# A change to a kernel

A Trainium2 kernel in raw Bass. Each change is traced through the code before it is run; then its result is given, and at the end why.

## The inputs

From the reference program:

~~~python
kernel_name = 'mk_seq_postln_d2_jaxref_r4_7ae0bc'
~~~

The reference program's inputs, by name, type and shape:

~~~text
L0_attn_x: float32 [2, 1024, 512]
L0_attn_cos: float32 [1024, 32]
L0_attn_sin: float32 [1024, 32]
L0_attn_Wq: float32 [512, 512]
L0_attn_Wk: float32 [512, 512]
L0_attn_Wv: float32 [512, 512]
L0_attn_Wo: float32 [512, 512]
L0_ffn_gate_up_packed: int32 [2816, 64]
L0_ffn_gate_up_scales: float16 [4, 2816]
L0_ffn_down_packed: int32 [512, 176]
L0_ffn_down_scales: float16 [11, 512]
L1_attn_Wq: float32 [32, 512]
L1_attn_Wk: float32 [32, 512]
L1_attn_Wog: float32 [512, 512]
L1_attn_Wig: float32 [512, 512]
L1_attn_Wo: float32 [512, 512]
L1_attn_g_norm_w: float32 [512]
L1_ffn_router_weight: float32 [512]
L1_ffn_router_bias: float32 [1]
L1_ffn_w1: float32 [512, 2048]
L1_ffn_b1: float32 [2048]
L1_ffn_w2: float32 [2048, 512]
L1_ffn_b2: float32 [512]
~~~

## The kernel

This version passes the check below. Parts that the changes do not touch are left out, as marked.

~~~python
from contextlib import ExitStack
import concourse.bass as bass
from concourse import mybir
F32 = mybir.dt.float32
F32R = mybir.dt.float32r
F16 = mybir.dt.float16
I32 = mybir.dt.int32
U16 = mybir.dt.uint16
ALU = mybir.AluOpType
ACT = mybir.ActivationFunctionType
AX = mybir.AxisListType
ds = bass.ds
P = 128
NB = 2
T = 1024
C = 512
KC = C // P
BLK = 512
TB = BLK // P
NBLK = NB * T // BLK
HEADS = 16
DH = C // HEADS
HG = P // DH
# ... lines 24 to 27 left out
DN_SLOTS = 8
SIGN_AND_MAGNITUDE = -0x72000000
FP16_UNBIAS = 16384.0
def three_products(pe, out, lh, ll, rh, rl, first, last):
    pe.matmul(out, lh, rh, start=first, stop=False)
    pe.matmul(out, ll, rh, start=False, stop=False)
    return pe.matmul(out, lh, rl, start=False, stop=last)
# ... lines 35 to 50 left out
class Constants:
    def __init__(self, nc, ctx):
        def sb(name, shape, dt=F32):
            return ctx.enter_context(nc.sbuf_tensor(name, shape, dt))
        self.ident = sb("ident", [P, P])
        self.ones = sb("ones", [P, P])
        self.before = sb("before", [P, P])
        self.head_mask = sb("head_mask", [P, P])
# ... lines 59 to 62 left out
        self.steps = ctx.enter_context(nc.semaphore("const_steps"))
        self.ready = ctx.enter_context(nc.semaphore("const_ready"))
    def make_ones(self, pool):
        pool.memset(self.ones[:, :], 1.0).then_inc(self.steps, 1)
        pool.wait_ge(self.steps, 1)
    def make(self, pool):
        k = 1
        def done(ins):
            nonlocal k
            k += 1
            ins.then_inc(self.steps, 1)
            pool.wait_ge(self.steps, k)
# ... lines 75 to 92 left out
        pool.affine_select(out=v, in_=v, compare_op=ALU.is_ge, fill=0.0, base=DH - 1,
                           pattern=[[DH, HG], [0, DH]], channel_multiplier=-1).then_inc(self.ready, 1)
class Carried:
    def __init__(self, nc, ctx):
# ... lines 97 to 99 left out
        ctx.enter_context(nc.sbuf_tensor("arena", [P, size // 4], F32))
        self.ps = ctx.enter_context(nc.psum_tensor("ps", [P, 8, 512], F32))
        put = self.put
        self.x = [put(f"x{n}", [P, TB, C], 8 * n) for n in range(NBLK)]
        self.xt_hi = [put(f"xt_hi{i}", [P, KC, BLK], 32 + 16 * i, F32R) for i in range(2)]
        self.xt_lo = [put(f"xt_lo{i}", [P, KC, BLK], 40 + 16 * i, F32R) for i in range(2)]
        self.xt_raw = [put(f"xt_raw{i}", [P, KC, BLK], 40 + 16 * i) for i in range(2)]
# ... lines 107 to 116 left out
    def put(self, name, shape, at, dt=F32):
        return self.nc.alloc_sbuf_tensor_at(name, shape, dt, offset=self.at + int(at * 1024))
def linear_attention(nc, x_in, xT, wT, gu_packed, gu_scales, dn_packed, dn_scales, dn_parts, carried, const):
    ctx, sems = ExitStack(), []
    with ctx:
        def sb(name, shape, dt=F32):
            return ctx.enter_context(nc.sbuf_tensor(name, shape, dt))
        def sem(name):
            sems.append(nc.alloc_semaphore(name))
            return sems[-1]
        put = carried.put
        x, xt_hi, xt_lo, xt_raw = carried.x, carried.xt_hi, carried.xt_lo, carried.xt_raw
        gu_val, dn_val, gu_scale, shift = carried.gu_val, carried.dn_val, carried.gu_scale, carried.shift
# ... lines 130 to 137 stand in the diff
        q_at = [[184, 96], [184, 116]]
        q_hi_at = [[20, 192], [108, 192]]
# ... lines 140 to 145 left out
        kv = [put(f"a_kv{b}", [P, KC, P], q_at[b][1]) for b in range(NB)]
        kvt_hi = [put(f"a_kvt_hi{b}", [P, KC, P], q_at[b][1] + 2, F32R) for b in range(NB)]
        kvt_lo = [put(f"a_kvt_lo{b}", [P, KC, P], q_at[b][1] + 4, F32R) for b in range(NB)]
        k_sum = [put(f"a_k_sum{b}", [P, KC, PAD + P // SEL], (28.25, 148)[b]) for b in range(NB)]
# ... lines 150 to 152 left out
                                                for i, name in enumerate(("all", "hi", "lo")))
        SLOTS_A = 6
# ... lines 155 to 162 stand in the diff
        st = [sb(f"a_st{i}", [P, 6]) for i in range(3)]
        mv = [sb(f"a_mv{i}", [P, 2]) for i in range(3)] + [carried.last_mv]
        off = [sb(f"a_off{i}", [P, 1]) for i in range(2)]
        filler = sb("a_filler", [P, 1])
# ... lines 167 to 177 stand in the diff
            return 2 if b == NB - 1 and t == NT - 2 else t % 2
# ... lines 179 to 185 stand in the diff
        s_xt = [sem(f"a_xt_loaded{n}") for n in range(NBLK)]
        s_xth = sem("a_xt_hi_done")
        s_xtl = sem("a_xt_lo_done")
        s_x2l = sem("a_third_xt_lo_done")
# ... lines 190 to 197 left out
        s_dss = sem("a_dn_scale_parts_stored")
        s_pk = [sem(f"a_packed_loaded{i}") for i in range(len(nib_at))]
# ... lines 200 to 221 stand in the diff
        s_mh = sem("a_merged_hi_done")
        s_ml = sem("a_merged_lo_done")
# ... lines 224 to 230 left out
        s_r = sem("a_residual_added")
# ... lines 232 to 241 left out
        NGU = 2 * IT
        NCHUNK = NGU + DN_SLOTS
        def nib_slot(n):
            return n % SLOTS_A if n < LATE_CHUNK else 4 + (n - LATE_CHUNK) % SLOTS_B
# ... lines 246 to 249 left out
        def _(sp):
            def packed(n):
                i = nib_slot(n)
                held = use_of_slot(n)[1]
                if held is not None:
                    sp.wait_ge(s_v, held + 1)
                elif n >= LATE_CHUNK:
                    sp.wait_ge(s_y, NT)
                if n < NGU:
                    for kk in range(KC):
                        sp.dma_start(nib[i][:, kk * P:(kk + 1) * P], gu_packed[:, kk, n * P:(n + 1) * P].unsqueeze(1)
                                     .to_broadcast([P // NIB, NIB, P])).then_inc(s_pk[i], 16)
                else:
# ... lines 263 to 268 stand in the diff
                first, last = TB * n + tiles[0], TB * n + tiles[-1] + 1
# ... lines 270 to 278 stand in the diff
            packed(2)
            sp.dma_start(w_raw[WQ][:, :, :], wT[WQ]).then_inc(s_w[0], 16)
            for n in range(3, 6):
                packed(n)
            sp.dma_start(w_raw[WO][:, :, :], wT[WO]).then_inc(s_w[1], 16)
# ... lines 284 to 291 stand in the diff
            packed(LATE_CHUNK)
            packed(LATE_CHUNK + 1)
            sp.wait_ge(s_v, LATE_CHUNK)
            rows_of(1, range(TB), s_xr[1])
            sp.wait_ge(s_q, KC)
# ... lines 297 to 306 stand in the diff
            rows_of(3, range(TB - 1, TB), s_xr3)
            sp.wait_ge(s_dss, 32)
            sp.wait_ge(s_xr3, 16)
        @block.scalar
        def _(act):
            def x_high(n):
# ... lines 313 to 315 left out
                act.activation(xt_hi[n % 2][:, :, :], xt_raw[n % 2][:, :, :], ACT.Copy).then_inc(s_xth, 1)
            def weight_high(i):
                act.wait_ge(s_w[i - WQ], 16)
                act.activation(w_hi[i][:, :, :], w_raw[i][:, :, :], ACT.Copy).then_inc(s_wh[i], 1)
            def values(n):
                act.wait_ge(s_n2, n + 1)
                if n >= LATE_CHUNK:
                    act.wait_ge(s_y, NT)
                out = gu_val[:, n, :, :].rearrange("p k o -> p (k o)") if n < NGU else dn_val[:, n - NGU, :]
# ... lines 325 to 355 stand in the diff
                act.wait_ge(s_m, KC * b + g + 1)
                act.activation(m_hi[b][g][:, :], ps[:, GROUP + g, :], ACT.Copy).then_inc(s_mh, 1)
            def query_high(b, h, g):
                act.wait_ge(s_qs, 2 * KC * b + KC * h + g + 1)
                act.activation(q_hi[b][h][:, g, :], q[b][h][:, g, :], ACT.Copy).then_inc(s_qh, 1)
            def normalise(b, t):
                i = NT * b + t
                r = x[2 * b + t // TB][:, t % TB, :]
                act.wait_ge(s_shf, i + 1)
                act.activation(r, r, ACT.Identity, bias=off[i % 2][:, :], scale=rstd[t % 2][:, :]).then_inc(s_out, 1)
# ... lines 366 to 378 stand in the diff
                for n in range(NT):
                    if b and n == 0:
# ... lines 381 to 387 stand in the diff
                        elif n == 1:
                            weight_high(WQ)
                        elif n == 3:
                            weight_high(WO)
                        elif n == 5:
                            act.wait_ge(s_gs, 16)
                            act.activation(gu_scale[:, :, :], gu_scale16[:, :, :], ACT.Copy).then_inc(s_gsc, 1)
                    elif n == 0:
# ... lines 396 to 413 stand in the diff
                if b:
# ... lines 415 to 417 left out
                query_exp(b, 1, 2)
# ... lines 419 to 421 left out
                query_exp(b, 1, 3)
# ... lines 423 to 426 left out
                for g in range(KC):
# ... lines 428 to 433 stand in the diff
            def done(ins):
# ... lines 435 to 438 left out
            def x_low(n):
                dve.wait_ge(s_xth, n)
                dve.tensor_tensor(xt_lo[n % 2][:, :, :], xt_raw[n % 2][:, :, :], xt_hi[n % 2][:, :, :].bitcast(F32),
                                  ALU.subtract).then_inc(s_xtl, 1)
            def weight_low(i):
                dve.wait_ge(s_wh[i], 1)
                dve.tensor_tensor(w_lo[i][:, :, :], w_raw[i][:, :, :], w_hi[i][:, :, :].bitcast(F32), ALU.subtract).then_inc(s_wl[i], 1)
# ... lines 446 to 451 left out
            def keys(b, n):
# ... lines 453 to 485 stand in the diff
            def inverse(b, h):
                dve.wait_ge(s_z, 2 * b + h + 1)
                dve.wait_ge(s_bc, 2 * b + h)
                done(dve.tensor_scalar(inv[b][:, :], ps[:, SMALL, 0:P], 1e-6, None, ALU.add))
                dve.reciprocal(inv[b][:, :], inv[b][:, :]).then_inc(s_zi, 1)
            def normalised(b, h, g):
                dve.wait_ge(s_bc, 2 * b + h + 1)
                dve.tensor_tensor(q[b][h][:, g, :], ps[:, GROUP + g, :], q[b][h][:, g, :], ALU.mult).then_inc(s_qs, 1)
            def query_low(b, h, g):
                dve.wait_ge(s_qh, 2 * KC * b + KC * h + g + 1)
                dve.tensor_tensor(q_lo[b][h][:, g, :], q[b][h][:, g, :], q_hi[b][h][:, g, :].bitcast(F32), ALU.subtract).then_inc(s_ql, 1)
            def rows_low(c):
                dve.wait_ge(s_fh, c + 1)
                dve.tensor_tensor(xt_lo[0][:, c, :], ps[:, ROWS_T, :], xt_hi[0][:, c, :].bitcast(F32), ALU.subtract).then_inc(s_fl, 1)
            def residual(b, t):
                i = NT * b + t
# ... lines 502 to 505 left out
                dve.tensor_tensor(r, ps[:, Y_BANK[b][t], :], r, ALU.add).then_inc(s_r, 1)
            def statistics(b, t):
                i = NT * b + t
                n, u = 2 * b + t // TB, t % TB
                dve.wait_ge(s_r, i + 1)
# ... lines 511 to 515 left out
                dve.tensor_scalar(var[t % 2][:, :], mv[mv_of(b, t)][:, 1:2], LN_EPS, None, ALU.add).then_inc(s_var, 1)
# ... lines 517 to 546 stand in the diff
                        elif n == 2:
                            weight_low(WQ)
                        elif n == 4:
                            weight_low(WO)
                        elif n == 6:
# ... lines 552 to 555 left out
                            dve.tensor_tensor(dn_scale_lo[:, :], dn_scale16[:, :], dn_scale_hi[:, :], ALU.subtract).then_inc(s_dsp, 1)
                    elif n == 1:
# ... lines 558 to 574 stand in the diff
                queries(b, 1, 1)
# ... lines 576 to 582 left out
                queries(b, 1, 2)
# ... lines 584 to 588 left out
                queries(b, 1, 3)
# ... lines 590 to 607 left out
            finish(1, 6)
# ... lines 609 to 616 stand in the diff
            v = sel[:, :, :].rearrange("p c (h e) -> p c h e", e=DH)
            for g in range(KC):
                pool.wait_ge(s_sel, g + 1)
                pool.affine_select(out=v, in_=v, compare_op=ALU.not_equal, fill=1.0, base=-g * P // KC,
                                   pattern=[[-SEL, TB], [-1, HG], [0, DH]], channel_multiplier=1).then_inc(s_sel, 1)
# ... lines 622 to 628 stand in the diff
                b, t = divmod(i, NT)
                scale = rstd[rstd_of(b, t)]
                pool.wait_ge(s_out, max(0, i - 1))
                pool.tensor_tensor(scale[:, :], var[i % 2][:, :], const.minus_half[:, 0:1], ALU.pow).then_inc(s_rstd, 1)
                if i < NB * NT - 2:
                    pool.wait_ge(s_rstd, i + 1)
                    pool.tensor_scalar(off[i % 2][:, :], mv[t % 3][:, 0:1], scale[:, :], -1.0, ALU.mult, ALU.mult).then_inc(s_shf, 1)
        @block.tensor
        def _(pe):
            def warm_up(count):
# ... lines 639 to 666 stand in the diff
                        pe.matmul(ps[:, k_bank(0, n), :], xt_hi[0][:, c, n * P:(n + 1) * P], w_hi[WK][:, c, :], start=c == 0, stop=False)
                    pe.wait_ge(s_x0l, c + 1)
                    for n in range(TB):
# ... lines 670 to 712 stand in the diff
                pe.wait_ge(s_ks, b + 1)
                pe.wait_ge(s_qr, 2 * KC * b + KC * (h + 1))
                if h == 0:
                    pe.wait_ge(s_kvl, b + 1)
                else:
                    pe.wait_ge(s_zi, 2 * b + 1)
                for t in range(TB):
                    for g in range(KC):
                        ins = pe.matmul(ps[g * DH:(g + 1) * DH, SMALL, 0:P], k_sum[b][:, g, PAD - SEL * t:PAD - SEL * t + DH],
                                        q[b][h][:, g, t * P:(t + 1) * P], start=(t == 0), stop=(t == TB - 1), skip_group_check=True)
                ins.then_inc(s_z, 1)
            def spread(b, h):
# ... lines 725 to 730 left out
                for t in range(TB):
                    for g in range(KC):
                        d = slice(g * DH, (g + 1) * DH)
                        ins = pe.matmul(ps[:, GROUP + g, t * P:(t + 1) * P], sel[d, t, :], inv[b][d, :], start=True, stop=True)
                ins.then_inc(s_bc, 1)
            def project_out(b, t):
# ... lines 737 to 743 left out
                elif t == 1 - b:
                    pe.wait_ge(s_qr, 2 * KC * b + KC + 3)
                elif t == 2:
                    pe.wait_ge(s_qr, 2 * KC * (b + 1))
                elif t == 3:
                    pe.wait_ge(s_zi, 2 * b + 2)
                else:
                    pe.wait_ge(s_r, NT * b + t - 3)
                for c in range(KC):
# ... lines 753 to 755 left out
                    ins = three_products(pe, ps[:, Y_BANK[b][t], :], q_hi[b][h][:, c, lhs], q_lo[b][h][:, c, lhs],
                                         m_hi[b][c][:, :], m_lo[b][c][:, :], c == 0, c == KC - 1)
                ins.then_inc(s_y, 1)
            def transpose_rows(c):
# ... lines 760 to 762 left out
                for t in range(TB):
                    ins = pe.transpose(ps[:, ROWS_T, t * P:(t + 1) * P], x[0][:, t, c * P:(c + 1) * P], const.ident[:, :])
                ins.then_inc(s_ft, 1)
            warm_up(WARM)
# ... lines 767 to 787 stand in the diff
                query(b, 1, 1)
# ... lines 789 to 791 left out
                query(b, 1, 2)
                if b:
                    transpose_rows(2)
                query(b, 1, 3)
# ... lines 796 to 801 left out
                for t in range(2, NT):
# ... lines 803 to 805 left out
class FinishRows:
    def __init__(self, nc, x, y, junk, const, sb, sem):
        self.x, self.y, self.junk, self.const = x, y, junk, const
# ... lines 809 to 820 left out
        self.s_r = sem("fresidual_added")
# ... lines 822 to 826 left out
    def take(self, act, b, t, y, s_dn):
        act.wait_ge(s_dn, IT * (b + 1))
        act.wait_ge(self.s_r, TB * b)
        act.activation(self.y[:, t, :], y, ACT.Copy).then_inc(self.s_ye, 1)
# ... lines 831 to 836 left out
    def mean_square(self, dve, b):
        dve.wait_ge(self.s_ss, TB * b + TB)
        dve.tensor_scalar(self.ms[:, :], self.ss[:, :], 1.0 / C, RMS_EPS, ALU.mult, ALU.add).then_inc(self.s_ms, 1)
    def inverse_rms(self, pool, b):
        pool.wait_ge(self.s_ms, b + 1)
        pool.tensor_tensor(self.rms[:, :], self.ms[:, :], self.const.minus_half[:, :], ALU.pow).then_inc(self.s_rms, 1)
    def residual(self, dve, b, t):
# ... lines 844 to 846 left out
        dve.scalar_tensor_tensor(out=x[:, t, :], in0=self.y[:, t, :], scalar=self.rms[:, t:t + 1], in1=x[:, t, :],
                                 op0=ALU.mult, op1=ALU.add).then_inc(self.s_r, 1)
    def statistics(self, dve, b, t):
        dve.wait_ge(self.s_r, TB * b + t + 1)
# ... lines 851 to 885 left out
def feed_forward_to_end(nc, carried, dn_packed, dn_parts, wqkT, wogT, wigT, woT, norm_w, router_w, router_b, x3, score,
# ... lines 887 to 889 left out
    with ctx:
        def sb(name, shape, dt=F32):
            return ctx.enter_context(nc.sbuf_tensor(name, shape, dt))
        def sem(name):
            sems.append(nc.alloc_semaphore(name))
            return sems[-1]
        WQK, WIG, WOG, WO = range(4)
        NW = 4
        REP = P // DK
        w_cols = [P, C, C, C]
        put = carried.put
        x, xt_hi, xt_lo = carried.x, carried.xt_hi, carried.xt_lo
# ... lines 902 to 917 left out
        w_raw = [put("gw_qk_raw", [P, KC, P], 192)] + [put("gw_raw", [P, KC, C], 64)] * 2 + [put("gwo_raw", [P, KC, C], 124)]
        w_hi = [put(f"gw_hi{i}", [P, KC, w_cols[i]], w_at[i][0], F32R) for i in range(NW)]
        w_lo = [put(f"gw_lo{i}", [P, KC, w_cols[i]], w_at[i][1], F32R) for i in range(NW)]
# ... lines 921 to 996 left out
        ps = carried.ps
# ... lines 998 to 1029 left out
        s_wh = sem("gw_hi_done")
        s_wl = sem("gw_lo_done")
# ... lines 1032 to 1034 left out
        s_xtl = sem("bxt_lo_done")
# ... lines 1036 to 1077 left out
        s_r = sem("gresidual_added")
# ... lines 1079 to 1258 left out
        def _(act):
# ... lines 1260 to 1265 left out
            def down_values(j):
# ... lines 1267 to 1269 left out
                act.activation(dn_val[:, j - DN_SLOTS, :], nib[j - DN_SLOTS][:, :].bitcast(F16)[:, 1:2 * C:2], ACT.Copy,
                               scale=FP16_UNBIAS).then_inc(s_dv, 1)
# ... lines 1272 to 1513 left out
        def _(dve):
# ... lines 1515 to 1619 left out
            def mask(n, t):
# ... lines 1621 to 2109 left out
        def _(pe):
# ... lines 2111 to 2242 left out
            def outputs(n, t):
# ... lines 2244 to 2255 left out
                for chunks_of_o in ((0, 1), (2, 3)) if n == 0 else (range(KC),):
                    for j in chunks_of_o:
                        bank, cols = out_at(n, j)
                        ins = pe.matmul(ps[:, bank, cols], x[n][:, t, j * P:(j + 1) * P], at[t % 2][:, :], start=True, stop=first)
                    if not first:
                        if n == 0 and 2 in chunks_of_o:
                            pe.wait_ge(s_two, t)
                        for j in chunks_of_o:
                            bank, cols = out_at(n, j)
# ... lines 2265 to 2505 left out
def transformer_two_layers(nc, x, xT, wqT, wkT, wvT, woT, gu_packed, gu_scales, dn_packed, dn_scales,
# ... lines 2507 to 2514 left out
    with ExitStack() as ctx:
        const = Constants(nc, ctx)
# ... lines 2517 to 2554 left out
    for name, value in laid_out.items():
# ... lines 2556 to 2561 left out
~~~

## The check

Each version is built for the chip and then run in the instruction-level simulator with its race detector on. The run must end, and the outputs must be finite and agree with the reference within bounds. A version can fail by a data race, a semaphore race, a deadlock, NaN or inf, wrong values, a read of memory that it has not written, or a refusal by the build. The simulator fills memory that was never written with NaN and refuses most reads of bytes that still belong to an earlier tile.

## Change 1, to the kernel above

~~~diff
--- before.py
+++ after.py
@@ -130,8 +130,8 @@
         WK, WV, WQ, WO = range(4)
         NT = T // P
         at_of_w = [(108, 116), (124, 132), (140, 160), (168, 176)]
-        w_hi = [put(f"a_w_hi{i}", [P, KC, C], at_of_w[i][0], F32R) for i in range(4)]
-        w_lo = [put(f"a_w_lo{i}", [P, KC, C], at_of_w[i][1], F32R) for i in range(4)]
+        w_hi = [None if i == WV else put(f"a_w_hi{i}", [P, KC, C], at_of_w[i][0], F32R) for i in range(4)]
+        w_lo = [None if i == WV else put(f"a_w_lo{i}", [P, KC, C], at_of_w[i][1], F32R) for i in range(4)]
         w_raw = [put(f"a_w_raw{i}", [P, KC, C], at_of_w[i][1]) for i in range(4)]
         SEL = 4
         PAD = 3 * SEL
@@ -155,8 +155,16 @@
         SLOTS_B, LATE_CHUNK = 6, 16
         nib_at = [8, 10, 12, 14, 16, 18, 192, 194, 196, 198]
         nib = [put(f"a_nib{i}", [P, C], at_, I32) for i, at_ in enumerate(nib_at)]
-        k = [put(f"a_k{i}", [P, C], 20 + 2 * i) for i in range(2)]
-        v1 = [put(f"a_v1_{i}", [P, HEADS, DH + 1], 24 + i * 66 / 32) for i in range(2)]
+        KB = 3
+        k_at = [(20, 24), (22, 26), (184, 186)]
+        k = [put(f"a_k{i}", [P, C], k_at[i][0]) for i in range(KB)]
+        k_lo = [put(f"a_k_lo{i}", [P, C], k_at[i][0], F32R) for i in range(KB)]
+        k_hi = [put(f"a_k_hi{i}", [P, C], k_at[i][1], F32R) for i in range(KB)]
+        k_acc = put("a_k_acc", [P, C], 190)
+        xr = [put(f"a_xr{i}", [P, C], 124 + 2 * i) for i in range(2)]
+        xr_lo = [put(f"a_xr_lo{i}", [P, C], 124 + 2 * i, F32R) for i in range(2)]
+        xr_hi = [put(f"a_xr_hi{i}", [P, C], 128 + 2 * i, F32R) for i in range(2)]
+        xk = put("a_xk", [P, KC, C], 124)
         gu_scale16 = put("a_gu_scale16", [P, 2 * IT, KC], 29, F16)
         e = put("a_e", [P, C], 30)
         lane = sb("a_lane", [P, 1], I32)
@@ -167,11 +175,12 @@
         var = [sb(f"a_var{i}", [P, 1]) for i in range(2)]
         rstd = [sb(f"a_rstd{i}", [P, 1]) for i in range(2)] + [carried.last_rstd]
         ps = carried.ps
-        KV, SMALL, PROJ, GROUP, ROWS_T = 0, 1, 4, 4, 0
-        Q_BANK = (2, 3, 2, 3)
+        SUMS, SMALL, PROJ, GROUP, ROWS_T = 0, 1, 4, 4, 0
         Y_BANK = ((0, 2, 3, 1, 0, 2, 3, 1), (2, 0, 3, 1, 2, 0, 3, 1))
         def k_bank(b, n):
-            return (PROJ, PROJ + 2, Q_BANK[0], Q_BANK[1])[n] if b == 0 and n < TB else PROJ + 2 * (n % 2)
+            return PROJ + n % TB
+        def q_bank(h, m):
+            return 2 + m % 2 if h else (4, 5, 6, 3)[m]
         def mv_of(b, t):
             return 3 if b == NB - 1 and t == NT - 2 else t % 3
         def rstd_of(b, t):
@@ -179,7 +188,11 @@
         s_x0 = [sem(f"a_first_xt_loaded{c}") for c in range(KC)]
         s_x0h = sem("a_first_xt_hi_done")
         s_x0l = sem("a_first_xt_lo_done")
-        s_kvw = [[sem(f"a_{name}_loaded{c}") for c in range(KC)] for name in ("wk", "wv")]
+        s_wk = [sem(f"a_wk_loaded{c}") for c in range(KC)]
+        s_wv = sem("a_wv_loaded")
+        s_xrl = [sem(f"a_row_tile_loaded{i}") for i in range(2)]
+        s_xrh = sem("a_row_tile_hi_done")
+        s_xrlo = sem("a_row_tile_lo_done")
         s_w = [sem(f"a_{name}_loaded") for name in ("wq", "wo")]
         s_wh = [sem(f"a_w_hi_done{i}") for i in range(4)]
         s_wl = [sem(f"a_w_lo_done{i}") for i in range(4)]
@@ -200,22 +213,25 @@
         s_n1 = sem("a_nibble_shifted")
         s_n2 = sem("a_nibble_masked")
         s_v = sem("a_values_done")
-        s_k0 = sem("a_first_k_projected")
-        s_proj = sem("a_k_v_projected")
+        s_proj = sem("a_k_projected")
         s_ek = sem("a_k_exp_done")
         s_k = sem("a_k_ready")
-        s_vr = sem("a_v_ready")
-        s_ones = sem("a_ones_ready")
-        s_kvt = sem("a_kv_tile_added")
+        s_kh = sem("a_k_hi_done")
+        s_kl = sem("a_k_lo_done")
+        s_ka = sem("a_k_accumulated")
+        s_xk = sem("a_xk_tile_added")
+        s_xka = sem("a_xk_taken_by_act")
+        s_xkd = sem("a_xk_taken_by_dve")
+        s_kst = sem("a_k_totalled")
         s_q = sem("a_q_projected")
         s_er = sem("a_q_negative_part")
         s_eq = sem("a_q_exp_done")
         s_qr = sem("a_q_ready")
         s_zero = sem("a_k_sum_zeroed")
         s_sel = sem("a_selection_step")
-        s_kvb = sem("a_kv_blocks_ready")
+        s_kvb = sem("a_kv_masked")
         s_ks = sem("a_k_sums_ready")
-        s_kvtp = sem("a_kv_transposed")
+        s_kvtp = sem("a_kv_formed")
         s_kvh = sem("a_kv_hi_done")
         s_kvl = sem("a_kv_lo_done")
         s_m = sem("a_weights_merged")
@@ -263,6 +279,12 @@
                     j = n - NGU
                     sp.dma_start(nib[i][:, :], dn_packed[j * (P // NIB):(j + 1) * (P // NIB), :].unsqueeze(1)
                                  .to_broadcast([P // NIB, NIB, C])).then_inc(s_pk[i], 16)
+            def row_tile(i):
+                if i % NT >= 2:
+                    sp.wait_ge(s_xk, i - 1)
+                elif i >= NT:
+                    sp.wait_ge(s_kvtp, 1)
+                sp.dma_start(xr[i % 2][:, :], x_in[i, :, :]).then_inc(s_xrl[i % 2], 16)
             def block_of_xt(n):
                 sp.dma_start(xt_raw[n % 2][:, :, :], xT[:, :, n * BLK:(n + 1) * BLK]).then_inc(s_xt[n], 16)
             def rows_of(n, tiles, s):
@@ -270,9 +292,9 @@
                 sp.dma_start(x[n][:, tiles[0]:tiles[-1] + 1, :], x_in[first:last, :, :].rearrange("t p c -> p t c")).then_inc(s, 16)
             for c in range(KC):
                 sp.dma_start(xt_raw[0][:, c, :], xT[:, c, 0:BLK]).then_inc(s_x0[c], 16)
-                sp.dma_start(w_raw[WK][:, c, :], wT[WK][:, c, :]).then_inc(s_kvw[WK][c], 16)
-            for c in range(KC):
-                sp.dma_start(w_raw[WV][:, c, :], wT[WV][:, c, :]).then_inc(s_kvw[WV][c], 16)
+                sp.dma_start(w_raw[WK][:, c, :], wT[WK][:, c, :]).then_inc(s_wk[c], 16)
+            row_tile(0)
+            row_tile(1)
             packed(0)
             packed(1)
             block_of_xt(1)
@@ -284,8 +306,17 @@
             sp.dma_start(gu_scale16[:, :, :], gu_scales).then_inc(s_gs, 16)
             sp.dma_start(dn_scale16[:, :], dn_scales).then_inc(s_ds, 16)
             rows_of(0, range(TB), s_xr[0])
-            for n in range(6, LATE_CHUNK):
+            sp.dma_start(w_raw[WV][:, :, :], wT[WV]).then_inc(s_wv, 16)
+            for n in range(6, 11):
                 packed(n)
+            row_tile(2)
+            for n in range(11, 14):
+                packed(n)
+            row_tile(3)
+            for n in range(14, LATE_CHUNK):
+                packed(n)
+            for i in range(4, NT):
+                row_tile(i)
             sp.wait_ge(s_dsp, 2)
             sp.dma_start(dn_parts[0], dn_scale_hi[:, :]).then_inc(s_dss, 16)
             sp.dma_start(dn_parts[1], dn_scale_lo[:, :]).then_inc(s_dss, 16)
@@ -297,10 +328,19 @@
             block_of_xt(2)
             sp.wait_ge(s_q, 2 * KC)
             block_of_xt(3)
-            for n in range(LATE_CHUNK + 2, NCHUNK):
+            row_tile(NT)
+            row_tile(NT + 1)
+            for n in range(LATE_CHUNK + 2, NCHUNK - 3):
                 packed(n)
+            row_tile(NT + 2)
+            for n in range(NCHUNK - 3, NCHUNK - 1):
+                packed(n)
+            row_tile(NT + 3)
+            packed(NCHUNK - 1)
+            for i in range(NT + 4, 2 * NT):
+                row_tile(i)
             sp.wait_ge(s_v, NCHUNK)
-            sp.wait_ge(s_kvt, NT * NB)
+            sp.wait_ge(s_xk, NT * NB)
             rows_of(2, range(TB), s_xr[2])
             rows_of(3, range(TB - 1), s_xr[3])
             sp.wait_ge(s_qr, 4 * KC)
@@ -325,31 +365,34 @@
                 act.activation(out, nib[nib_slot(n)][:, :].bitcast(F16)[:, 1:2 * C:2], ACT.Copy, scale=FP16_UNBIAS).then_inc(s_v, 1)
             def key_exp(b, n):
                 i = NT * b + n
-                if i < TB:
-                    act.wait_ge(s_k0, i + 1)
-                else:
-                    act.wait_ge(s_proj, i + 1)
+                act.wait_ge(s_proj, i + 1)
                 act.wait_ge(s_k, i)
                 act.wait_ge(s_qr, 2 * KC * b)
                 act.activation(e[:, :], ps[:, k_bank(b, n), :], ACT.Exp).then_inc(s_ek, 1)
-            def value(b, n):
-                i = NT * b + n
-                act.wait_ge(s_proj, i + 1)
-                act.wait_ge(s_kvt, max(0, i - 1))
-                act.wait_ge(s_ones, 2 * b + 2)
-                act.activation(v1[n % 2][:, :, 0:DH], ps[:, PROJ + 2 * (n % 2) + 1, :].rearrange("p (h e) -> p h e", h=HEADS),
-                               ACT.Copy).then_inc(s_vr, 1)
+            def key_high(b, n):
+                act.wait_ge(s_k, NT * b + n + 1)
+                act.activation(k_hi[n % KB][:, :], k[n % KB][:, :], ACT.Copy).then_inc(s_kh, 1)
+            def row_tile_high(i):
+                act.wait_ge(s_xrl[i % 2], 16 * (i // 2 + 1))
+                act.wait_ge(s_xk, max(0, i - 1))
+                if i == NT:
+                    act.wait_ge(s_kvtp, 1)
+                act.activation(xr_hi[i % 2][:, :], xr[i % 2][:, :], ACT.Copy).then_inc(s_xrh, 1)
+            def take_xk(b):
+                act.wait_ge(s_xk, NT * (b + 1))
+                for c in range(2):
+                    act.activation(xk[:, c, :], ps[:, c, :], ACT.Copy).then_inc(s_xka, 1)
             def query_exp(b, h, m):
                 i = 2 * KC * b + KC * h + m
                 act.wait_ge(s_q, i + 1)
                 act.wait_ge(s_qr, i)
                 act.wait_ge(s_k, NT * (b + 1))
-                act.activation(e[:, :], ps[:, Q_BANK[m], :], ACT.Relu, scale=-1.0).then_inc(s_er, 1)
+                act.activation(e[:, :], ps[:, q_bank(h, m), :], ACT.Relu, scale=-1.0).then_inc(s_er, 1)
                 act.wait_ge(s_er, i + 1)
                 act.activation(e[:, :], e[:, :], ACT.Exp, scale=-1.0).then_inc(s_eq, 1)
             def kv_high(b):
-                act.wait_ge(s_kvtp, b + 1)
-                act.activation(kvt_hi[b][:, :, :], ps[:, SMALL, :].rearrange("p (g n) -> p g n", g=KC), ACT.Copy).then_inc(s_kvh, 1)
+                act.wait_ge(s_kvb, b + 1)
+                act.activation(kvt_hi[b][:, :, :], kv[b][:, :, :], ACT.Copy).then_inc(s_kvh, 1)
             def merged_high(b, g):
                 if b == 0:
                     act.wait_ge(s_dss, 32)
@@ -366,13 +409,13 @@
             def rows_high(c):
                 act.wait_ge(s_ft, c + 1)
                 act.activation(xt_hi[0][:, c, :], ps[:, ROWS_T, :], ACT.Copy).then_inc(s_fh, 1)
-            for i in (WK, WV):
-                for c in range(KC):
-                    if i == WK:
-                        act.wait_ge(s_x0[c], 16)
-                        act.activation(xt_hi[0][:, c, :], xt_raw[0][:, c, :], ACT.Copy).then_inc(s_x0h, 1)
-                    act.wait_ge(s_kvw[i][c], 16)
-                    act.activation(w_hi[i][:, c, :], w_raw[i][:, c, :], ACT.Copy).then_inc(s_wh[i], 1)
+            for c in range(KC):
+                act.wait_ge(s_x0[c], 16)
+                act.activation(xt_hi[0][:, c, :], xt_raw[0][:, c, :], ACT.Copy).then_inc(s_x0h, 1)
+                act.wait_ge(s_wk[c], 16)
+                act.activation(w_hi[WK][:, c, :], w_raw[WK][:, c, :], ACT.Copy).then_inc(s_wh[WK], 1)
+            row_tile_high(0)
+            row_tile_high(1)
             unpacked = ({1: (0, 1), 2: (2,), 3: (3, 4), 4: (5, 6, 7), 5: (8, 9), 6: (10, 11, 12), 7: (13, 14, 15)},
                         {1: (16,), 2: (17, 18), 3: (19, 20), 4: (21, 22), 5: (23, 24), 6: (25, 26), 7: (27, 28)})
             for b in range(NB):
@@ -381,7 +424,7 @@
                         normalise(0, NT - 2)
                         normalise(0, NT - 1)
                     key_exp(b, n)
-                    value(b, n)
+                    key_high(b, n)
                     if b == 0:
                         if n == 0:
                             x_high(1)
@@ -396,18 +439,22 @@
                         x_high(3)
                     for i in unpacked[b].get(n, ()):
                         values(i)
+                    if n >= 3:
+                        row_tile_high(NT * b + n - 1)
+                row_tile_high(NT * b + NT - 1)
                 query_exp(b, 0, 0)
                 if b:
                     values(NCHUNK - 1)
                 query_exp(b, 0, 1)
+                take_xk(b)
+                query_exp(b, 0, 2)
                 kv_high(b)
-                query_exp(b, 0, 2)
+                query_exp(b, 0, 3)
                 merged_high(b, 0)
                 merged_high(b, 1)
-                query_exp(b, 0, 3)
+                query_exp(b, 1, 0)
                 merged_high(b, 2)
                 merged_high(b, 3)
-                query_exp(b, 1, 0)
                 if b:
                     rows_high(0)
                 query_exp(b, 1, 1)
@@ -428,6 +475,9 @@
                     query_high(b, 1, g)
                 for t in range(NT - 2):
                     normalise(b, t)
+                if b == 0:
+                    row_tile_high(NT)
+                    row_tile_high(NT + 1)
         @block.vector
         def _(dve):
             step = 0
@@ -453,33 +503,42 @@
                 i = NT * b + n
                 dve.wait_ge(s_ek, i + 1)
                 done(dve.tensor_scalar(e[:, :], e[:, :], 1.0, None, ALU.min))
-                dve.wait_ge(s_kvt, max(0, i - 1))
-                if b:
+                if n >= KB:
+                    dve.wait_ge(s_xk, i - KB + 1)
+                elif b:
                     dve.wait_ge(s_y, TB)
-                dve.scalar_tensor_tensor(out=k[n % 2][:, :], in0=ps[:, k_bank(b, n), :], scalar=0.0, in1=e[:, :],
+                dve.scalar_tensor_tensor(out=k[n % KB][:, :], in0=ps[:, k_bank(b, n), :], scalar=0.0, in1=e[:, :],
                                          op0=ALU.max, op1=ALU.add).then_inc(s_k, 1)
+            def key_low(b, n):
+                i = NT * b + n
+                dve.wait_ge(s_kh, i + 1)
+                dve.wait_ge(s_ka, i + 1)
+                dve.tensor_tensor(k_lo[n % KB][:, :], k[n % KB][:, :], k_hi[n % KB][:, :].bitcast(F32), ALU.subtract).then_inc(s_kl, 1)
+            def take_xk(b):
+                dve.wait_ge(s_xk, NT * (b + 1))
+                for c in range(2, KC):
+                    dve.tensor_copy(xk[:, c, :], ps[:, c, :]).then_inc(s_xkd, 1)
             def queries(b, h, m):
                 i = 2 * KC * b + KC * h + m
                 dve.wait_ge(s_eq, i + 1)
                 if h:
                     dve.wait_ge(s_m, KC * (b + 1))
-                dve.scalar_tensor_tensor(out=q[b][h][:, m, :], in0=ps[:, Q_BANK[m], :], scalar=0.0, in1=e[:, :],
+                dve.scalar_tensor_tensor(out=q[b][h][:, m, :], in0=ps[:, q_bank(h, m), :], scalar=0.0, in1=e[:, :],
                                          op0=ALU.max, op1=ALU.add).then_inc(s_qr, 1)
             def kv_blocks(b):
-                sums = ps[:, KV, 0:KC * (DH + 1)].rearrange("p (g e) -> p g e", g=KC)
+                dve.wait_ge(const.ready, 1)
+                dve.wait_ge(s_kvtp, b + 1)
+                dve.tensor_tensor(kv[b][:, :, :], ps[:, SMALL, :].rearrange("p (g n) -> p g n", g=KC),
+                                  const.head_mask[:, :].unsqueeze(1).to_broadcast([P, KC, P]), ALU.mult).then_inc(s_kvb, 1)
+            def key_sums(b):
                 mask = const.head_mask[:, :].rearrange("p (h e) -> p h e", e=DH)
-                dve.wait_ge(const.ready, 1)
                 dve.wait_ge(s_zero, b + 1)
-                dve.wait_ge(s_kvt, NT * (b + 1))
-                dve.tensor_tensor(kv[b][:, :, :].rearrange("p g (h e) -> p g h e", e=DH),
-                                  sums[:, :, 0:DH].unsqueeze(2).to_broadcast([P, KC, HG, DH]),
-                                  mask.unsqueeze(1).to_broadcast([P, KC, HG, DH]), ALU.mult).then_inc(s_kvb, 1)
-                dve.tensor_tensor(k_sum[b][:, :, PAD:PAD + SEL], sums[:, :, DH:DH + 1].to_broadcast([P, KC, HG]),
+                dve.wait_ge(s_kst, b + 1)
+                dve.tensor_tensor(k_sum[b][:, :, PAD:PAD + SEL], ps[:, SUMS, 0:KC].unsqueeze(2).to_broadcast([P, KC, HG]),
                                   mask[:, :, 0].unsqueeze(1).to_broadcast([P, KC, HG]), ALU.mult).then_inc(s_ks, 1)
             def kv_low(b):
                 dve.wait_ge(s_kvh, b + 1)
-                dve.tensor_tensor(kvt_lo[b][:, :, :], ps[:, SMALL, :].rearrange("p (g n) -> p g n", g=KC),
-                                  kvt_hi[b][:, :, :].bitcast(F32), ALU.subtract).then_inc(s_kvl, 1)
+                dve.tensor_tensor(kvt_lo[b][:, :, :], kv[b][:, :, :], kvt_hi[b][:, :, :].bitcast(F32), ALU.subtract).then_inc(s_kvl, 1)
             def merged_low(b, g):
                 dve.wait_ge(s_mh, KC * b + g + 1)
                 dve.tensor_tensor(m_lo[b][g][:, :], ps[:, GROUP + g, :], m_hi[b][g][:, :].bitcast(F32), ALU.subtract).then_inc(s_ml, 1)
@@ -517,30 +576,26 @@
             def finish(b, t):
                 residual(b, t)
                 statistics(b, t)
-            for i in range(2):
-                dve.memset(v1[i][:, :, DH:DH + 1], 1.0).then_inc(s_ones, 1)
             dve.wait_ge(s_ln, 1)
             dve.tensor_scalar(lane[:, :], lane[:, :], NIB - 1, 2, ALU.bitwise_and, ALU.logical_shift_left).then_inc(s_shift, 1)
             dve.wait_ge(s_shift, 1)
             dve.tensor_scalar(shift[:, :], lane[:, :], -1.0, 28.0, ALU.mult, ALU.add).then_inc(s_shift, 1)
             dve.wait_ge(s_shift, 2)
-            for i in (WK, WV):
-                for c in range(KC):
-                    if i == WK:
-                        dve.wait_ge(s_x0h, c + 1)
-                        dve.tensor_tensor(xt_lo[0][:, c, :], xt_raw[0][:, c, :], xt_hi[0][:, c, :].bitcast(F32), ALU.subtract).then_inc(s_x0l, 1)
-                    dve.wait_ge(s_wh[i], c + 1)
-                    dve.tensor_tensor(w_lo[i][:, c, :], w_raw[i][:, c, :], w_hi[i][:, c, :].bitcast(F32), ALU.subtract).then_inc(s_wl[i], 1)
+            for c in range(KC):
+                dve.wait_ge(s_x0h, c + 1)
+                dve.tensor_tensor(xt_lo[0][:, c, :], xt_raw[0][:, c, :], xt_hi[0][:, c, :].bitcast(F32), ALU.subtract).then_inc(s_x0l, 1)
+                dve.wait_ge(s_wh[WK], c + 1)
+                dve.tensor_tensor(w_lo[WK][:, c, :], w_raw[WK][:, c, :], w_hi[WK][:, c, :].bitcast(F32), ALU.subtract).then_inc(s_wl[WK], 1)
             masked = ({0: (0, 1), 1: (2,), 2: (3, 4), 3: (5, 6, 7), 4: (8, 9), 5: (10, 11, 12), 6: (13, 14, 15)},
                       {0: (16,), 1: (17, 18), 2: (19, 20), 3: (21, 22), 4: (23, 24), 5: (25, 26), 6: (27, 28), 7: (29,)})
             for b in range(NB):
                 for n in range(NT):
                     if b and n == 0:
-                        for i in range(2):
-                            dve.memset(v1[i][:, :, DH:DH + 1], 1.0).then_inc(s_ones, 1)
                         finish(0, NT - 2)
                         finish(0, NT - 1)
                     keys(b, n)
+                    if n:
+                        key_low(b, n - 1)
                     if b == 0:
                         if n == 1:
                             x_low(1)
@@ -558,17 +613,20 @@
                         x_low(3)
                     for i in masked[b].get(n, ()):
                         nibbles(i)
-                kv_blocks(b)
+                key_low(b, NT - 1)
                 queries(b, 0, 0)
                 queries(b, 0, 1)
+                take_xk(b)
+                queries(b, 0, 2)
+                kv_blocks(b)
+                key_sums(b)
                 kv_low(b)
-                queries(b, 0, 2)
+                queries(b, 0, 3)
                 merged_low(b, 0)
                 merged_low(b, 1)
-                queries(b, 0, 3)
+                queries(b, 1, 0)
                 merged_low(b, 2)
                 merged_low(b, 3)
-                queries(b, 1, 0)
                 inverse(b, 0)
                 if b:
                     rows_low(0)
@@ -609,8 +667,28 @@
         @block.gpsimd
         def _(pool):
             pool.iota(lane[:, :], pattern=[[0, 1]], base=0, channel_multiplier=1).then_inc(s_ln, 1)
+            def row_tile_low(i):
+                pool.wait_ge(s_xrh, i + 1)
+                pool.tensor_tensor(xr_lo[i % 2][:, :], xr[i % 2][:, :], xr_hi[i % 2][:, :].bitcast(F32), ALU.subtract).then_inc(s_xrlo, 1)
+            def accumulate_keys(b, n):
+                i = NT * b + n
+                pool.wait_ge(s_k, i + 1)
+                if n:
+                    pool.wait_ge(s_ka, i)
+                    pool.tensor_tensor(k_acc[:, :], k_acc[:, :], k[n % KB][:, :], ALU.add).then_inc(s_ka, 1)
+                else:
+                    pool.tensor_copy(k_acc[:, :], k[0][:, :]).then_inc(s_ka, 1)
+            def keys_and_row_tiles(b):
+                for n in range(KB):
+                    accumulate_keys(b, n)
+                for n in range(KB, NT):
+                    accumulate_keys(b, n)
+                    row_tile_low(NT * b + n - 1)
+                row_tile_low(NT * b + NT - 1)
             const.make_ones(pool)
-            pool.wait_ge(s_xtl, 1)
+            row_tile_low(0)
+            row_tile_low(1)
+            keys_and_row_tiles(0)
             const.make(pool)
             pool.memset(k_sum[0][:, :, :], 0.0).then_inc(s_zero, 1)
             pool.memset(sel[:, :, :], 0.0).then_inc(s_sel, 1)
@@ -622,7 +700,11 @@
             pool.wait_ge(s_xth, 2)
             pool.tensor_tensor(xt_lo[0][:, :, :], xt_raw[0][:, :, :], xt_hi[0][:, :, :].bitcast(F32), ALU.subtract).then_inc(s_x2l, 1)
             for i in range(NB * NT - 1):
-                if i == NT:
+                if i == NT - 2:
+                    row_tile_low(NT)
+                    row_tile_low(NT + 1)
+                elif i == NT:
+                    keys_and_row_tiles(1)
                     pool.wait_ge(s_y, NT)
                     pool.memset(k_sum[1][:, :, :], 0.0).then_inc(s_zero, 1)
                 pool.wait_ge(s_var, i + 1)
@@ -639,28 +721,21 @@
                 pe.wait_ge(const.steps, 1)
                 for _ in range(count):
                     pe.matmul(ps[:, 3, 0:P], const.ones[:, :], const.ones[:, :], start=True, stop=True)
-            def tile_kv(b, n, weights=(WK, WV)):
+            def tile_k(b, n):
                 i = NT * b + n
                 h, t = n // TB, n % TB
-                bank = PROJ + 2 * (n % 2)
-                if n < 2:
+                if n < TB:
                     pe.wait_ge(s_qs, 2 * KC * b)
+                    pe.wait_ge(s_x2l, 1)
                 else:
-                    pe.wait_ge(s_k, i - 1)
-                    pe.wait_ge(s_vr, i - 1)
-                if b and h == 0:
-                    pe.wait_ge(s_x2l, 1)
-                elif h:
-                    pe.wait_ge(s_xtl, b + h)
-                for w in weights:
-                    for c in range(KC):
-                        if i == 0:
-                            pe.wait_ge(s_wl[w], c + 1)
-                        ins = three_products(pe, ps[:, bank + w, :], xt_hi[h][:, c, t * P:(t + 1) * P], xt_lo[h][:, c, t * P:(t + 1) * P],
-                                             w_hi[w][:, c, :], w_lo[w][:, c, :], c == 0, c == KC - 1)
+                    pe.wait_ge(s_k, i - TB + 1)
+                    pe.wait_ge(s_xtl, b + 1)
+                for c in range(KC):
+                    ins = three_products(pe, ps[:, k_bank(b, n), :], xt_hi[h][:, c, t * P:(t + 1) * P], xt_lo[h][:, c, t * P:(t + 1) * P],
+                                         w_hi[WK][:, c, :], w_lo[WK][:, c, :], c == 0, c == KC - 1)
                 ins.then_inc(s_proj, 1)
             def first_keys():
-                for c in range(KC):
+                for c in range(KC - 1):
                     pe.wait_ge(s_x0h, c + 1)
                     pe.wait_ge(s_wh[WK], c + 1)
                     for n in range(TB):
@@ -670,43 +745,60 @@
                         pe.matmul(ps[:, k_bank(0, n), :], xt_lo[0][:, c, n * P:(n + 1) * P], w_hi[WK][:, c, :], start=False, stop=False)
                     pe.wait_ge(s_wl[WK], c + 1)
                     for n in range(TB):
-                        ins = pe.matmul(ps[:, k_bank(0, n), :], xt_hi[0][:, c, n * P:(n + 1) * P], w_lo[WK][:, c, :], start=False, stop=c == KC - 1)
-                        if c == KC - 1:
-                            ins.then_inc(s_k0, 1)
-            def add_kv(b, n):
+                        pe.matmul(ps[:, k_bank(0, n), :], xt_hi[0][:, c, n * P:(n + 1) * P], w_lo[WK][:, c, :], start=False, stop=False)
+                c = KC - 1
+                pe.wait_ge(s_x0l, KC)
+                pe.wait_ge(s_wl[WK], KC)
+                for n in range(TB):
+                    three_products(pe, ps[:, k_bank(0, n), :], xt_hi[0][:, c, n * P:(n + 1) * P], xt_lo[0][:, c, n * P:(n + 1) * P],
+                                   w_hi[WK][:, c, :], w_lo[WK][:, c, :], False, True).then_inc(s_proj, 1)
+            def add_xk(b, n):
                 i = NT * b + n
-                pe.wait_ge(s_k, i + 1)
-                pe.wait_ge(s_vr, i + 1)
-                if n == 0 and b:
-                    pe.wait_ge(s_r, NT * b - 2)
-                for g in range(KC):
-                    for j in range(HG):
-                        h = HG * g + j
-                        ins = pe.matmul(ps[j * DH:(j + 1) * DH, KV, g * (DH + 1):(g + 1) * (DH + 1)], k[n % 2][:, h * DH:(h + 1) * DH],
-                                        v1[n % 2][:, h, :], start=(n == 0 and g == 0), stop=(n == NT - 1), skip_group_check=True)
-                ins.then_inc(s_kvt, 1)
+                pe.wait_ge(s_kh, i + 1)
+                if n == 0:
+                    pe.wait_ge(s_r, NT * b)
+                for c in range(KC):
+                    pe.matmul(ps[:, c, :], xr_hi[n % 2][:, c * P:(c + 1) * P], k_hi[n % KB][:, :], start=n == 0, stop=False)
+                pe.wait_ge(s_xrlo, i + 1)
+                for c in range(KC):
+                    pe.matmul(ps[:, c, :], xr_lo[n % 2][:, c * P:(c + 1) * P], k_hi[n % KB][:, :], start=False, stop=False)
+                pe.wait_ge(s_kl, i + 1)
+                for c in range(KC):
+                    ins = pe.matmul(ps[:, c, :], xr_hi[n % 2][:, c * P:(c + 1) * P], k_lo[n % KB][:, :], start=False, stop=n == NT - 1)
+                ins.then_inc(s_xk, 1)
             def query(b, h, m):
                 i = 2 * KC * b + KC * h + m
                 pe.wait_ge(s_wl[WQ], 1)
-                if h == 0 and m < 2:
-                    pe.wait_ge(s_r, NT * b)
+                if h == 0 and m < 3:
+                    pe.wait_ge(s_k, NT * b + 5 + m)
+                elif h == 0:
+                    pe.wait_ge(s_xkd, 2 * (b + 1))
                 else:
                     pe.wait_ge(s_qr, i - 1)
                 for c in range(KC):
-                    ins = three_products(pe, ps[:, Q_BANK[m], :], w_hi[WQ][:, c, m * P:(m + 1) * P], w_lo[WQ][:, c, m * P:(m + 1) * P],
+                    ins = three_products(pe, ps[:, q_bank(h, m), :], w_hi[WQ][:, c, m * P:(m + 1) * P], w_lo[WQ][:, c, m * P:(m + 1) * P],
                                          xt_hi[h][:, c, :], xt_lo[h][:, c, :], c == 0, c == KC - 1)
                 ins.then_inc(s_q, 1)
-            def transpose_kv(b):
-                pe.wait_ge(s_kvb, b + 1)
-                pe.wait_ge(s_r, NT * b)
+            def form_kv(b):
+                pe.wait_ge(s_wv, 16)
+                pe.wait_ge(s_xka, 2 * (b + 1))
+                pe.wait_ge(s_xkd, 2 * (b + 1))
                 for g in range(KC):
-                    ins = pe.transpose(ps[:, SMALL, g * P:(g + 1) * P], kv[b][:, g, :], const.ident[:, :])
+                    for c in range(KC):
+                        ins = pe.matmul(ps[:, SMALL, g * P:(g + 1) * P], w_raw[WV][:, c, g * P:(g + 1) * P], xk[:, c, g * P:(g + 1) * P],
+                                        start=c == 0, stop=c == KC - 1)
                 ins.then_inc(s_kvtp, 1)
+            def total_keys(b):
+                pe.wait_ge(const.steps, 1)
+                pe.wait_ge(s_ka, NT * (b + 1))
+                for g in range(KC):
+                    ins = pe.matmul(ps[:, SUMS, g:g + 1], k_acc[:, g * P:(g + 1) * P], const.ones[:, 0:1], start=True, stop=True)
+                ins.then_inc(s_kst, 1)
             def merge(b, g):
                 pe.wait_ge(s_wl[WO], 1)
                 pe.wait_ge(s_kvl, b + 1)
                 pe.wait_ge(s_k, NT * (b + 1))
-                pe.wait_ge(s_vr, NT * (b + 1))
+                pe.wait_ge(s_qr, 2 * KC * b + min(g + 1, 3))
                 three_products(pe, ps[:, GROUP + g, :], kvt_hi[b][:, g, :], kvt_lo[b][:, g, :], w_hi[WO][:, g, :], w_lo[WO][:, g, :],
                                True, True).then_inc(s_m, 1)
             def normalisers(b, h):
@@ -767,21 +859,27 @@
             for b in range(NB):
                 if b == 0:
                     first_keys()
-                for n in range(NT):
-                    tile_kv(b, n, (WV,) if b == 0 and n < TB else (WK, WV))
-                    if n:
-                        add_kv(b, n - 1)
+                else:
+                    for n in range(TB):
+                        tile_k(b, n)
+                for n in range(TB, NT):
+                    add_xk(b, n - TB)
+                    tile_k(b, n)
+                add_xk(b, NT - 4)
+                add_xk(b, NT - 3)
                 query(b, 0, 0)
-                add_kv(b, NT - 1)
+                add_xk(b, NT - 2)
                 query(b, 0, 1)
-                transpose_kv(b)
+                add_xk(b, NT - 1)
                 query(b, 0, 2)
+                form_kv(b)
+                total_keys(b)
+                query(b, 0, 3)
                 merge(b, 0)
                 merge(b, 1)
-                query(b, 0, 3)
+                query(b, 1, 0)
                 merge(b, 2)
                 merge(b, 3)
-                query(b, 1, 0)
                 normalisers(b, 0)
                 if b:
                     transpose_rows(0)
~~~

### Trace

1. The hunks in order, without judgement.
- `w_hi[WV]`, `w_lo[WV]` become None; `w_raw[WV]` stays at 132..140 KiB.
- `k`, `k_lo` at 20, 22, 184; `k_hi` at 24, 26, 186; `k_acc` at 190; `xr`/`xr_lo` at 124, 126; `xr_hi` at 128, 130; `xk` at 124..132. `v1` goes.
- K banks become 4 + n%4. Query banks are 4,5,6,3 for h=0 and 2,3,2,3 for h=1. SUMS is bank 0.
- Semaphores: 12 removed, 16 added.
- SP gains `row_tile` loads and a late WV load. ACT gains `key_high`, `row_tile_high`, `take_xk`. DVE gains `key_low`, `take_xk`, `key_sums` and a new `kv_blocks`. Pool gains `row_tile_low`, `accumulate_keys`. PE gains `add_xk`, `form_kv`, `total_keys` and a new order.

2. Algebra. `add_xk` gives bank c, partition p, column j = sum over t of x[t, cP+p]·k[t, j]. `form_kv` gives for each g the sum over c of WV[c, v]·xk[c, k], so partitions are v features and columns are k features. The old transpose of kv had this layout. The block-diagonal `head_mask` is symmetric, so masking afterwards is equal. `total_keys` puts column sums of `k_acc` on k-feature partitions, one column per g, and `key_sums` broadcasts that over HG = 4. The values match, and all three hi/lo products are present.

3. K slots. Does keys(n) overwrite slot n%3 too early? At i=3 it waits `s_xk` ≥ 1, so `add_xk(0)` has finished reading `k_hi[0]` and `k_lo[0]`. At i=7 it waits 5, tile 4. `key_high` follows `s_k` and inherits this. `key_low` writes over `k` in place after `s_kh` ≥ i+1 (ACT has read) and `s_ka` ≥ i+1 (Pool has read). Closed for b=0.

4. At b=1, n<3, the slots lie under q[0][0] (184..192) and q_hi[0][0] (20..28). `dve.wait_ge(s_y, TB)` means project_out(0, 0..3) is done, the readers of half 0. `accumulate_keys(1,0)` writes 190 only after `s_k` ≥ 9, which follows that wait. Closed.

5. In the other direction, queries(b,0,0) writes 184..186 over `k_lo[2]`, last used by tile 5. `query(b,0,0)` is issued after `add_xk(b,5)`, and the Trainium skill's tensor engine page states that MATMULs complete in program order, so `s_q`, then `s_eq`, cover it. m=1 covers `k_hi[2]` likewise. m=3 covers `k_acc`: `total_keys` precedes query(b,0,3) on PE. Closed.

6. Row tiles. row_tile(i), i%8≥2, waits `s_xk` ≥ i-1, so tile i-2 of the same slot is consumed, and with it ACT's and Pool's reads. Each `s_xrl` slot therefore has one DMA in flight. ACT waits 16·(i//2+1): 16, 32 and, for i=8, 80, the fifth load of slot 0. Tiles 8 and 9 wait `s_kvtp` ≥ 1, when the last read of `xk` in 124..132 is over. `row_tile_high(8)` waits it too. `take_xk` writes `xk` after `s_xk` ≥ 8(b+1), when `xr` and `xr_hi` are dead. Closed.

7. PSUM. `tile_k(0,4)` reuses bank 4 after `s_k` ≥ 1. `tile_k(1,0..3)` waits `s_qs` ≥ 8, so all GROUP banks are read. `add_xk(1,0)` writes banks 0..3 after `s_r` ≥ 8, so all residual reads are over. query(b,0,m), m<3, waits `s_k` ≥ 8b+5+m: the keys that read banks 4, 5, 6 last. query(b,0,3) on bank 3 waits `s_xkd`. query(b,1,0) on bank 2 follows `form_kv`, which waited `s_xkd`; query(b,1,1) on bank 3 waits `s_qr` ≥ 8b+4, the fourth query. merge(g) waits `s_qr` ≥ 8b+1, 2, 3, 3; bank 7 needs only `s_k` ≥ 8(b+1). SMALL and SUMS are written after `s_xka`. Normalisers reach SMALL after `s_kvl`, which follows `kv_blocks`. project_out t=1 for b=0 uses bank 2 after `s_qr` ≥ 7, exactly queries(0,1,2). No conflict.

8. `start=c == 0` in `form_kv` clears the bank's bits for each g. Earlier groups in that bank are complete, and the Trainium skill's PSUM page says only bits are cleared, not data. `total_keys` likewise has finished one-column groups. In `add_xk` each group has its own bank, so interleaving four groups is safe.

9. Deadlock, b=0: SP mixes row tiles with slot waits. packed(10) needs `s_v` ≥ 5, which values(4) at ACT n=3 gives, before `row_tile_high(2)`. To reach n=3, keys(3) needs `add_xk(0)`: tile 0, `key_low(0)` after keys(1), Pool's `row_tile_low(0)`; all available. packed(13) needs 8: values(7) at n=4, before `row_tile_high(3)`. packed(15) needs 10: values(9) at n=5, before `row_tile_high(4)`. Each is met just in time. keys(5) needs `add_xk(2)`; Pool runs `row_tile_low(2)` after `accumulate_keys(0,3)`, whose `s_k` ≥ 4 is met. keys(7) needs `add_xk(4)`, with row tile 4 lowered after accumulate 5. `row_tile(7)` needs `s_xk` ≥ 6, and `add_xk(5)` precedes query(0,0,0). No cycle.

10. Deadlock, b=1: NCHUNK is 30, since 28 is followed by `values(NCHUNK - 1)` and masked 29. packed(26) needs `s_v` ≥ 21: values(20) at n=3, before `row_tile_high(10)`. packed(28) needs 23: values(22) at n=4, before tile 11. packed(29) needs 24: values(23) at n=5, before tile 12. keys(1,3) needs `s_xk` ≥ 9 and so only tile 8. Pool takes tiles 8 and 9 at i=6, before waiting `s_var` ≥ 7; ACT produces them after normalise(0,5), which needs `s_shf` ≥ 6, already given. finish(0,6) and finish(0,7) run on DVE before keys(1,0), so Pool passes i=7 and enters `keys_and_row_tiles(1)`. No cycle.

11. Tail of each half. ACT: exp 0, exp 1, `take_xk`, exp 2, `kv_high`, exp 3, merged 0/1, exp (1,0). PE: query 2, `form_kv`, `total_keys`, query 3, merges 0/1, query (1,0). DVE: queries 2, `kv_blocks`, `key_sums`, `kv_low`, queries 3. `s_zero` ≥ 1 comes after Pool's b=0 work, which needs only tile 7. `s_zero` ≥ 2 comes after tile 15 and `s_y` ≥ 8. These orders agree.

12. Late rows: SP waits `s_xk` ≥ 16 and `s_v` ≥ 30 before rows_of(2) writes 16..24 and rows_of(3) writes 24..30; the `k` and `k_hi` readers are over. kv[1] at 116 overwrites `w_lo[WK]` after every tile_k(1). `w_raw[WV]` is loaded whole and waited by `s_wv`.

13. Legality. Pool touches only SBUF. F32R operands are written under F32R names by ACT, DVE and Pool. DVE's `kv_blocks` has one PSUM input. `form_kv` and `total_keys` pair F32 with F32. Each new semaphore is raised by one engine or by one slot's DMAs. The total semaphore count cannot be formed; it grows by 4.

14. No fault was found. The riskiest access is the reuse of 184..192 and 20..28 by b=1 keys, closed by `dve.wait_ge(s_y, TB)`; next is SP's interleaving, whose waits are each met just before ACT needs the tile. The forecast is a pass, with leftover doubt in the unprinted lines.

Verdict before the run: it passes the check (chance of passing: 86 in 100).

### Result

The version failed with a data race.

~~~text
RaceCondition: Single-core race (core 0)
WRITE(a_xr_hi0_137) without proper synchronization with prior op READ(a_xr_hi0_137) which is PE instruction #107, but this WRITE is only synchronized with PE instructions through #70.
Prior Instruction I-1733 :  PE Matmult wait:S[a_k_hi_done]>=3 out=[dt.float32@ps_set:[[4096, 128], [1, 512]]] in=[dt.float32r@a_k_hi2_131_set:[[512, 128], [1, 512]], dt.float32r@a_xr_hi0_137_set:[[512, 128], [1, 128]]] start_tensor_calc=False stop_tensor_calc=False tile_size=(128, 128) tile_position=(0, 0) 
Current Instruction I-393 : ACT Activation wait:S[a_xk_tile_added]>=1 out=[dt.float32r@a_xr_hi0_137_set:[[512, 128], [1, 512]]] in=[dt.float32@a_xr0_133_set:[[512, 128], [1, 512]], 0, 1, 0] func=ActivationFunctionType.Copy  update:S[a_row_tile_hi_done]++1
~~~

## Trying a fix

The write is ACT's `row_tile_high(2)`: its `s_xk` wait of 1 releases `xr_hi[0]` after tile 0. The prior read, PE #107 with `a_k_hi_done` ≥ 3, is the first pass of `add_xk(0, 2)`, which should follow that write. For this tile the new `add_xk` waits only `s_kh` ≥ i + 1 before reading `xr_hi`; its `s_xrlo` wait comes after those matmuls. On ACT, `key_high(0, 2)` runs at n = 2 but `row_tile_high(2)` only at n = 3, after `key_high(0, 3)`. So PE may read tile 0's high part with tile 2's keys. The change must supply `s_xrh` ≥ i + 1 before the first pass. That wait covers every tile and keeps the high pass ahead of Pool's subtraction; moving the `s_xrlo` wait up would also order it. The low passes already have their waits.

~~~diff
--- before.py
+++ after.py
@@ -756,4 +756,5 @@
                 i = NT * b + n
                 pe.wait_ge(s_kh, i + 1)
+                pe.wait_ge(s_xrh, i + 1)
                 if n == 0:
                     pe.wait_ge(s_r, NT * b)
~~~

ACT raises `s_xrh` once per row tile in order, so i + 1 counts exactly the copy that `add_xk` reads. The later `s_xrlo` wait already depended on that copy, so the added wait brings no new cycle; it adds no memory and no semaphore. The printed waits for slots, banks and the second half recount cleanly. What remains is a fault behind this early one, chiefly in unprinted lines or the next phase's reuse of memory. Chance of passing: 84 in 100.

The patched version passed the check.

The pass bears out the missing `s_xrh` wait; nothing shows a second fault behind it, though the patched version was not run on a chip. The patch cures the fault and keeps the whole change. It gives up only an overlap that was never safe: the high pass can no longer start before its row tile's copy is done. Moving `pe.wait_ge(s_xrlo, i + 1)` above the first loop would also order the read, but would hold the high pass for Pool too.

## Why change 1 failed

A matmul must be ordered after the write of each operand that another engine makes, by a wait on that write or on something that follows it. Before the change, `add_kv` waited for both: `s_k` for `k` and `s_vr` for `v1`. The change replaced `v1` with the row tile and, from the third tile of each half on, left no wait ahead of the first read that covers its high copy. A chip can be harmed too: the Trainium skill's overview calls unsynchronised concurrent access to the same memory a real hazard. A stale high operand would enter `xk`; no run printed here shows wrong values.

The trace in hindsight. Step 6 says "tile i-2 of the same slot is consumed" and ends "Closed". That tests only that the old tile is no longer read before it is overwritten. It never asks whether the new tile is written before PE reads it.

A list of the waits on `s_xrh` would have shown one waiter in the failing version, Pool's `pool.wait_ge(s_xrh, i + 1)` in `row_tile_low`. Tiles 0 and 1 hide the gap: their `row_tile_high` calls precede `key_high(0, 0)` on ACT, so `s_kh` covers them. Step 9 even placed `row_tile_high(2)` at n=3, without setting it beside the `s_kh` count that `key_high` reaches at n=2.

Step 14 ranked other accesses as riskiest. The counts of 12 removed and 16 added semaphores in step 1 hold.

To carry over. When a matmul reads two operands made by separate instructions on other engines, check that each write is ordered before the first read, by its own wait or by a wait on something that follows the write. Do so on a middle trip, where the order of the producers can differ from that of the first tiles.
